# Rescheduled prologue and first-batch weight preparation, a transpose copy moved to VectorE, and a new VectorE step order

A Trainium2 kernel in raw Bass, reviewed for correctness before it was run.

## The reference

~~~python
import numpy as np
import jax
import jax.numpy as jnp
def _softmax(x, axis=-1):
    return jax.nn.softmax(x, axis=axis)
def _gelu(x):
    return jax.nn.gelu(x, approximate=True)
def _silu(x):
    return jax.nn.silu(x)
def _sigmoid(x):
    return jax.nn.sigmoid(x)
def _layernorm(x, axis=-1, eps=1e-05):
    m = jnp.mean(x, axis=axis, keepdims=True)
    v = jnp.var(x, axis=axis, keepdims=True)
    return (x - m) / jnp.sqrt(v + eps)
def _scatter_add(tgt, idx, src, axis=0):
    return tgt.at[idx].add(src)
def _segment_sum(src, seg, n):
    return jax.ops.segment_sum(src, seg, n)
kernel_name = 'mk_seq_postln_d1_jaxref_r8_890d24'
def setup_inputs(seed: int=0):
    np.random.seed(seed)
    _w = jnp.asarray
    def _L0_attn_setup():
        import jax, jax.numpy as jnp
        import numpy as np
        B, S, HID = (2, 256, 256)
        NH, D_NOPE, D_ROPE, D_Q, D_V, LORA = (16, 128, 64, 192, 128, 64)
        SCALE = D_Q ** (-0.5)
        EPS = 1e-06
        def _rms_norm(x, weight, eps=EPS):
            xf = x.astype(jnp.float32)
            var = jnp.mean(xf * xf, axis=-1, keepdims=True)
            return (weight * (xf * jax.lax.rsqrt(var + eps))).astype(x.dtype)
        def _rotate_half(x):
            half = x.shape[-1] // 2
            return jnp.concatenate([-x[..., half:], x[..., :half]], axis=-1)
        key = jax.random.key(seed)
        ks = jax.random.split(key, 5)
        return {'hidden_states': jax.random.normal(ks[0], (B, S, HID), dtype=jnp.float32), 'Wq': jax.random.normal(ks[1], (NH * D_Q, HID), dtype=jnp.float32) * 0.02, 'Wkva': jax.random.normal(ks[2], (LORA + D_ROPE, HID), dtype=jnp.float32) * 0.02, 'kv_a_norm_weight': jnp.ones((LORA,), dtype=jnp.float32), 'Wkvb': jax.random.normal(ks[3], (NH * (D_NOPE + D_V), LORA), dtype=jnp.float32) * 0.02, 'Wo': jax.random.normal(ks[4], (HID, NH * D_V), dtype=jnp.float32) * 0.02, 'cos': jnp.ones((1, D_ROPE), dtype=jnp.float32), 'sin': jnp.zeros((1, D_ROPE), dtype=jnp.float32)}
    _L0_attn_in = _L0_attn_setup()
    def _L0_ffn_setup():
        import jax, jax.numpy as jnp
        import numpy as np
        DIM_IN = 256
        DIM_HIDDEN = 1024
        key = jax.random.key(seed)
        k_x, k_g, k_u, k_d = jax.random.split(key, 4)
        s_in = 1.0 / np.sqrt(DIM_IN)
        s_hid = 1.0 / np.sqrt(DIM_HIDDEN)
        x = jax.random.normal(k_x, (4, 256, DIM_IN), dtype=jnp.float32)
        w_gate = jax.random.uniform(k_g, (DIM_HIDDEN, DIM_IN), jnp.float32, -s_in, s_in)
        w_up = jax.random.uniform(k_u, (DIM_HIDDEN, DIM_IN), jnp.float32, -s_in, s_in)
        w_down = jax.random.uniform(k_d, (DIM_IN, DIM_HIDDEN), jnp.float32, -s_hid, s_hid)
        return {'x': x, 'w_gate': w_gate, 'w_up': w_up, 'w_down': w_down}
    _L0_ffn_in = _L0_ffn_setup()
    _d = {'L0_attn_hidden_states': _L0_attn_in['hidden_states'], 'L0_attn_Wq': _L0_attn_in['Wq'], 'L0_attn_Wkva': _L0_attn_in['Wkva'], 'L0_attn_kv_a_norm_weight': _L0_attn_in['kv_a_norm_weight'], 'L0_attn_Wkvb': _L0_attn_in['Wkvb'], 'L0_attn_Wo': _L0_attn_in['Wo'], 'L0_attn_cos': _L0_attn_in['cos'], 'L0_attn_sin': _L0_attn_in['sin'], 'L0_ffn_w_gate': _L0_ffn_in['w_gate'], 'L0_ffn_w_up': _L0_ffn_in['w_up'], 'L0_ffn_w_down': _L0_ffn_in['w_down']}
    _x0 = _d['L0_attn_hidden_states']
    _d['L0_attn_hidden_states'] = jax.random.normal(jax.random.fold_in(jax.random.key(seed), 1), (8, 256, 256), dtype=_x0.dtype)
    del _x0
    return _d
def reference(L0_attn_hidden_states, L0_attn_Wq, L0_attn_Wkva, L0_attn_kv_a_norm_weight, L0_attn_Wkvb, L0_attn_Wo, L0_attn_cos, L0_attn_sin, L0_ffn_w_gate, L0_ffn_w_up, L0_ffn_w_down):
    def _L0_attn_ref(hidden_states, Wq, Wkva, kv_a_norm_weight, Wkvb, Wo, cos, sin):
        import jax, jax.numpy as jnp
        import numpy as np
        B, S, HID = (2, 256, 256)
        NH, D_NOPE, D_ROPE, D_Q, D_V, LORA = (16, 128, 64, 192, 128, 64)
        SCALE = D_Q ** (-0.5)
        EPS = 1e-06
        def _rms_norm(x, weight, eps=EPS):
            xf = x.astype(jnp.float32)
            var = jnp.mean(xf * xf, axis=-1, keepdims=True)
            return (weight * (xf * jax.lax.rsqrt(var + eps))).astype(x.dtype)
        def _rotate_half(x):
            half = x.shape[-1] // 2
            return jnp.concatenate([-x[..., half:], x[..., :half]], axis=-1)
        b, s, _ = hidden_states.shape
        q = (hidden_states @ Wq.T).reshape(b, s, NH, D_Q).transpose(0, 2, 1, 3)
        q_nope, q_pe = (q[..., :D_NOPE], q[..., D_NOPE:])
        ckv = hidden_states @ Wkva.T
        compressed_kv, k_pe = (ckv[..., :LORA], ckv[..., LORA:])
        k_pe = k_pe.reshape(b, s, 1, D_ROPE).transpose(0, 2, 1, 3)
        kv = _rms_norm(compressed_kv, kv_a_norm_weight) @ Wkvb.T
        kv = kv.reshape(b, s, NH, D_NOPE + D_V).transpose(0, 2, 1, 3)
        k_nope, v = (kv[..., :D_NOPE], kv[..., D_NOPE:])
        q_pe = q_pe * cos + _rotate_half(q_pe) * sin
        k_pe = k_pe * cos + _rotate_half(k_pe) * sin
        q_full = jnp.concatenate([q_nope, q_pe], axis=-1)
        k_full = jnp.concatenate([k_nope, jnp.broadcast_to(k_pe, (b, NH, s, D_ROPE))], axis=-1)
        scores = jnp.einsum('bhqd,bhkd->bhqk', q_full, k_full) * SCALE
        causal = jnp.tril(jnp.ones((s, s), dtype=bool))
        scores = jnp.where(causal, scores, jnp.finfo(scores.dtype).min)
        attn = jax.nn.softmax(scores.astype(jnp.float32), axis=-1).astype(v.dtype)
        out = jnp.einsum('bhqk,bhkd->bhqd', attn, v)
        out = out.transpose(0, 2, 1, 3).reshape(b, s, NH * D_V)
        return out @ Wo.T
    def _L0_ffn_ref(x, w_gate, w_up, w_down):
        import jax, jax.numpy as jnp
        import numpy as np
        DIM_IN = 256
        DIM_HIDDEN = 1024
        gate = jnp.einsum('bsd,hd->bsh', x, w_gate)
        up = jnp.einsum('bsd,hd->bsh', x, w_up)
        gated = jax.nn.silu(gate) * up
        return jnp.einsum('bsh,dh->bsd', gated, w_down)
    x = L0_attn_hidden_states
    x = _layernorm(x + _L0_attn_ref(x, L0_attn_Wq, L0_attn_Wkva, L0_attn_kv_a_norm_weight, L0_attn_Wkvb, L0_attn_Wo, L0_attn_cos, L0_attn_sin), axis=-1)
    x = _layernorm(x + _L0_ffn_ref(x, L0_ffn_w_gate, L0_ffn_w_up, L0_ffn_w_down), axis=-1)
    return x
_drawn_inputs = setup_inputs
def setup_inputs(seed=0):
    import zlib
    import numpy as np
    out = dict(_drawn_inputs(seed))
    spreads = {'L0_attn_kv_a_norm_weight': (1.0, 0.6),
     'L0_attn_cos': (1.0, 0.6),
     'L0_attn_sin': (0.0, 0.8)}
    factors = {'L0_attn_Wq': 8.0}
    for name, (base, spread) in spreads.items():
        noise = np.random.default_rng([zlib.crc32(name.encode()), seed]).standard_normal(out[name].shape)
        drawn = base * np.exp(spread * noise) if base else spread * noise
        out[name] = jnp.asarray(drawn.astype(out[name].dtype))
    for name, factor in factors.items():
        out[name] = (out[name] * factor).astype(out[name].dtype)
    return out
~~~

## The kernel before

This version passed the check below.

Parts that the change does not touch are left out, as marked.

~~~python
from contextlib import ExitStack
import concourse.bass as bass
from concourse import mybir
from concourse.alu_op_type import AluOpType as ALU
F32 = mybir.dt.float32
F32R = mybir.dt.float32r
ACT = mybir.ActivationFunctionType
P = 128
NB, S, HID = 8, 256, 256
NH, NOPE, ROPE, DV, LORA = 16, 128, 64, 128, 64
DQ = NOPE + ROPE
FF = 1024
NT = S // P
NC = HID // P
NP = NH // 2
NJ = FF // P
SCALE = float(DQ) ** -0.5
RMS_EPS = 1e-6
LN_EPS = 1e-5
MASKED = -3.0e38
TOP = 3.4e38
SLOTS = 6
SLOT = 896
READERS = {"WKVA": ("dve",), "XT": ("act",), "CKV": ("act",), "A": ("act", "dve"), "KT": ("act", "dve"),
           "WOT": ("act",), "B": ("act", "dve"), "F": ("act", "dve"), "OUT": ("dve",), "X1T": ("act", "dve"),
           "GU": ("act", "dve"), "DN": ("dve",)}
PROLOGUE = [("XT", 0, "Y"), ("WKVA", 0, "G"), ("CKV", 0, "Y"), ("A", 0, "G"), ("A", 1, "Y"), ("KT", 0, "G"),
            ("A", 2, "Y"), ("F", 0, "G"), ("F", 1, "Y")]
FIRST = [
    ([("WOT", 0, "G"), ("A", 3, "Y")], [("B", 0, "G")]),
    ([("WOT", 1, "Y"), ("A", 4, "G")], [("B", 1, "Y")]),
    ([("WOT", 2, "G"), ("A", 5, "Y")], [("B", 2, "G"), ("XT", 1, "Y")]),
    ([("WOT", 3, "G"), ("A", 6, "Y")], [("B", 3, "G"), ("CKV", 1, "Y")]),
    ([("WOT", 4, "G"), ("A", 7, "Y")], [("CNORM", 1, None), ("B", 4, "G"), ("F", 2, "Y")]),
    ([("WOT", 5, "G"), ("F", 3, "Y")], [("XSPLIT", 1, None), ("B", 5, "G"), ("F", 4, "Y")]),
    ([("WOT", 6, "G"), ("KT", 1, "Y")], [("B", 6, "G"), ("F", 5, "Y"), ("F", 6, "G")]),
    ([("WOT", 7, "Y"), ("F", 7, "G")], [("B", 7, "Y"), ("F", 8, "G"), ("F", 9, "Y")]),
]
REST = [("F", 10, "G"), ("F", 11, "Y")]
MIDDLE = [
    ([("OUTA", 0, None)], [("OUT", 0, "G")]),
    ([("OUT", 1, "Y")], [("XT", 1, "G")]),
    ([("CKV", 1, "Y")], [("X1T", 0, "G")]),
    ([("GU", 0, "Y")], [("CNORM", 1, None), ("GU", 1, "G"), ("GU", 2, "Y")]),
    ([("GU", 3, "G")], [("GU", 4, "Y"), ("GU", 5, "G")]),
    ([("GU", 6, "Y"), ("GU", 7, "G")], [("XSPLIT", 1, None)]),
    ([("KT", 1, "Y")], [("DN", 0, "G")]),
    ([("DN", 1, "Y")], []),
]
OF_NEXT = ("XT", "CKV", "CNORM", "XSPLIT", "KT")
def in_last(s, ahead, behind):
    if s == NP - 2:
        ahead, behind = ahead + behind, []
    if s >= NP - 2:
        ahead = [(kind, arg, {"G": "Y", "Y": "G"}[k]) for kind, arg, k in ahead]
    return tuple([e for e in events if e[0] not in OF_NEXT] for events in (ahead, behind))
LAST = [in_last(s, *events) for s, events in enumerate(MIDDLE)]
EPILOGUE = [("OUTA", 0, None), ("OUT", 0, "S"), ("OUT", 1, "R"),
            ("X1T", 0, "G"), ("GU", 0, "Y"), ("GU", 1, "S"), ("GU", 2, "R"), ("GU", 3, "G"), ("GU", 4, "Y"),
            ("GU", 5, "S"), ("GU", 6, "R"), ("GU", 7, "G"), ("DNA", 0, None), ("DNA", 1, None), ("DN", 0, "Y"),
            ("DN", 1, "S")]
AHEAD = {"middle": 0, "last": 0, "epilogue": NJ - 1}
def in_order(steps):
    return [e for ahead, behind in steps for e in ahead + behind]
DEFERRED = ("A", "WOT", "B", "F", "GU", "OUT", "DN")
LOADS = [e[:2] for e in PROLOGUE + in_order(FIRST) + REST if e[0] in "ABF"]
def layer(nc, x, wq, wkva, norm_w, wkvb, wo, cos, sin, w_gate, w_up, w_down, out):
    with ExitStack() as ctx:
        def sb(name, shape, dt=F32):
            return ctx.enter_context(nc.sbuf_tensor(name, shape, dt))
        def pb(name, shape):
            return ctx.enter_context(nc.psum_tensor(name, shape, F32))
        def sem(name):
            return ctx.enter_context(nc.semaphore(name))
        ident = sb("ident", [P, P])
# ... lines 76 to 129 left out
        h_sum = sb("h_sum", [P, 2, S])
        h_hi = sb("h_hi", [P, NJ, S], F32R)
        h_lo = sb("h_lo", [P, NJ, S], F32R)
        y = sb("y", [P, NT, HID])
        q_ps = pb("q_ps", [P, 2, S])
        s_ps = [pb(f"s_ps{h}", [P, 512]) for h in range(2)]
        t_ps = [pb(f"t_ps{h}", [P, 512]) for h in range(2)]
        o_ps = pb("o_ps", [P, 2, S])
        bank = {"G": pb("g_ps", [P, 512]), "Y": pb("y_ps", [P, 512]), "S": s_ps[0], "R": s_ps[1]}
        x_in_loaded, x_res_loaded, small_loaded = sem("x_in_loaded"), sem("x_res_loaded"), sem("small_loaded")
        wkva_loaded = sem("wkva_loaded")
        slot_loaded = [sem(f"slot_loaded{i}") for i in range(SLOTS)]
        zeroed, ident_ready, mask_ready, rot_ready = (
            sem("zeroed"), sem("ident_ready"), sem("mask_ready"), sem("rot_ready"))
        rope_chain, rope_ready = sem("rope_chain"), sem("rope_ready")
        full = {k: sem(f"{k}_full") for k in bank}
        read = {(k, e): sem(f"{k}_read_by_{e}") for k in bank for e in ("act", "dve")}
        q_done, q_act_ready, q_lo_ready = sem("q_done"), sem("q_act_ready"), sem("q_lo_ready")
        s_done, max_ready, exp_ready, rrow_ready, prob_ready, t_done, pt_hi_ready, pt_lo_ready = (
            [sem(f"{n}{h}") for h in range(2)] for n in (
                "s_done", "max_ready", "exp_ready", "rrow_ready", "prob_ready", "t_done", "pt_hi_ready",
                "pt_lo_ready"))
# ... lines 152 to 161 left out
        def plan():
            now = {("full", k): 0 for k in bank} | {(k, e): 0 for k in bank for e in ("act", "dve")}
            last_use = dict.fromkeys(bank)
            uses = {}
            def add(part, events, slope):
                for kind, arg, k in events:
                    if k is None:
                        continue
                    before = [(e, now[k, e]) for e in ("act", "dve")
                              if last_use[k] and e in READERS[last_use[k]]]
                    now["full", k] += 1
                    for e in READERS[kind]:
                        now[k, e] += 1
                    last_use[k] = kind
                    uses[part, kind, arg] = (k, before, now["full", k], {e: now[k, e] for e in READERS[kind]},
                                             {i: slope(i) for i in now})
            add("prologue", PROLOGUE, lambda i: 0)
            add("first", in_order(FIRST) + REST, lambda i: 0)
            start = dict(now)
            add("middle", in_order(MIDDLE), lambda i: 0)
            growth = {i: now[i] - start[i] for i in now}
            for key, use in uses.items():
                if key[0] == "middle":
                    use[4].update(growth)
            for i in now:
                now[i] = start[i] + growth[i] * (NB - 2)
            add("last", in_order(LAST), lambda i: 0)
            add("epilogue", EPILOGUE, lambda i: 0)
            return uses
        uses = plan()
        class Use:
# ... lines 193 to 204 left out
            def wait_read(self, eng, e):
                eng.wait_ge(read[self.bank, e], self.value(self.after[e], (self.bank, e)))
            @property
            def is_full(self):
# ... lines 209 to 213 left out
        def hold(eng, semaphore, count, passed):
            eng.wait_ge(semaphore, count)
            eng.sem_inc(passed, 1)
        def after(b, s, n):
            return (b, s + n) if s + n < NP else (b + 1, s + n - NP)
        def run(eng, prologue, step, epilogue):
            def steps(of, left=None):
                for b, s, events, part in of:
                    ahead, behind = ([(kind, arg, part, b) for kind, arg, _ in some] for some in events)
                    if part == "middle" and isinstance(b, int):
                        ahead = [(kind, arg, "first", b) for kind, arg, _ in REST] + ahead
                    leave = behind.pop() if behind and behind[-1][0] in DEFERRED else None
                    step(b, s, ahead, behind, leave, left, part)
                    left = leave
                return left
            def left_by_step_0(b):
                kind, arg, _ = MIDDLE[0][1][-1]
                return kind, arg, "middle", b
            prologue()
            steps([(0, s, FIRST[s], "first") for s in range(NP)] + [(1, 0, MIDDLE[0], "middle")])
            with eng.Fori(1, NB - 1) as b:
                steps([(b, s, MIDDLE[s], "middle") for s in range(1, NP)] + [(b + 1, 0, MIDDLE[0], "middle")],
                      left_by_step_0(b))
            left = steps([(NB - 1, s, LAST[s], "last") for s in range(1, NP)], left_by_step_0(NB - 1))
            assert left is None
            epilogue([(kind, arg, "epilogue", NB) for kind, arg, _ in EPILOGUE])
        def with_last(behind, leave):
            return behind + [leave] * bool(leave)
        def follows(b, s, n):
            return not (isinstance(b, int) and b * NP + s + n >= NB * NP)
        a_of = {n: i for i, n in enumerate(LOADS)}
        def slot_of(kind, arg):
            return stage[:, a_of[kind, arg] % SLOTS, :], slot_loaded[a_of[kind, arg] % SLOTS]
        N_DMAS = {"A": 4, "B": 2, "F": 1}
# ... lines 248 to 252 left out
        def _(sp):
            def load_x(b):
                sp.dma_start(x_in[:, :, :], x[b].rearrange("(t p) c -> p t c", p=P)).then_inc(x_in_loaded, 16)
            def load_res(b):
                sp.dma_start(x_res[:, :, :], x[b].rearrange("(t p) c -> p t c", p=P)).then_inc(x_res_loaded, 16)
            def store_y(b):
                sp.wait_ge(y_ready, b + 1)
                sp.dma_start(out[b].rearrange("(t p) c -> p t c", p=P), y[:, :, :]).then_inc(y_free, 16)
            def load_weights(n):
                kind, i = LOADS[n]
                to, loaded = slot_of(kind, i)
                if n >= SLOTS:
                    k, j = LOADS[n - SLOTS]
                    part = "prologue" if ("prologue", k, j) in uses else "first"
                    Use(part, k, j, 0).wait_full(sp)
                if kind == "A":
                    heads = wq.rearrange("(h r) c -> r h c", r=DQ)[:, 2 * i:2 * i + 2, :]
                    kv = wkvb.rearrange("(h r) c -> r h c", r=NOPE + DV)[0:NOPE, 2 * i:2 * i + 2, :]
                    sp.dma_start(to[:, 0:512].rearrange("p (h c) -> p h c", h=2), heads[0:NOPE]).then_inc(loaded, 16)
                    sp.dma_start(to[:, 512:640].rearrange("p (h c) -> p h c", h=2), kv).then_inc(loaded, 16)
                    for h in range(2):
                        sp.dma_start(to[h * ROPE:(h + 1) * ROPE, 640:896], heads[NOPE:DQ, h, :]).then_inc(loaded, 16)
                elif kind == "B":
                    kv = wkvb.rearrange("(h r) c -> r h c", r=NOPE + DV)[NOPE:NOPE + DV, 2 * i:2 * i + 2, :]
                    cols = wo[:, 2 * i * DV:2 * (i + 1) * DV].rearrange("(o p) c -> p o c", p=P)
                    sp.dma_start(to[:, 0:512].rearrange("p (o c) -> p o c", o=2), cols).then_inc(loaded, 16)
                    sp.dma_start(to[:, 512:640].rearrange("p (h c) -> p h c", h=2), kv).then_inc(loaded, 16)
                else:
                    which, jj = divmod(i, 4)
                    if which < 2:
                        w = (w_gate, w_up)[which].rearrange("(j p) c -> p j c", p=P)[:, 2 * jj:2 * jj + 2, :]
                    else:
                        w = w_down[:, 2 * jj * P:2 * (jj + 1) * P].rearrange("(o p) c -> p o c", p=P)
                    sp.dma_start(to[:, 0:512].rearrange("p (j c) -> p j c", j=2), w).then_inc(loaded, 16)
            load_x(0)
            sp.dma_start(wkva_raw[:, :], wkva).then_inc(wkva_loaded, 16)
            for n in range(len(LOADS)):
                load_weights(n)
                if n == 1:
                    Use("prologue", "XT", 0, 0).wait_full(sp)
                    load_x(1)
                if n == 5:
                    load_res(0)
            Use("first", "XT", 1, 0).wait_full(sp)
            load_x(2)
            with sp.Fori(1, NB - 2) as b:
                Use("middle", "OUT", 1, b).wait_read(sp, "dve")
                load_res(b)
                Use("middle", "XT", 1, b).wait_full(sp)
                load_x(b + 2)
                store_y(b - 1)
            Use("middle", "OUT", 1, NB - 2).wait_read(sp, "dve")
            load_res(NB - 2)
            store_y(NB - 3)
            Use("last", "OUT", 1, NB - 1).wait_read(sp, "dve")
            load_res(NB - 1)
            store_y(NB - 2)
# ... lines 310 to 312 left out
        def _(pe):
# ... lines 314 to 324 left out
            def queries(b, s):
# ... lines 326 to 328 left out
                if isinstance(b, int) and b == 0:
                    part = "prologue" if s < 3 else "first"
                    Use(part, "A", s, 0).wait_read(pe, "dve")
                for h in range(2):
                    n = 2 * s + h
# ... lines 334 to 373 left out
            def event(kind, arg, part, b):
                if kind in ("CNORM", "XSPLIT"):
                    return
                if kind == "OUTA":
                    for t in range(2):
                        Use(part, "OUT", t, b).wait_free(pe)
                    pe.wait_ge(ot_ready, done(b - 1, NP // 2 - 1))
                    for t in range(2):
# ... lines 382 to 384 left out
                if kind == "DNA":
                    use = Use(part, "DN", arg, b)
                    use.wait_free(pe)
                    down(b, use.ps, arg, range(AHEAD[part]))
                    return
                use = Use(part, kind, arg, b)
                ps = use.ps
                if kind != "OUT" and (kind != "DN" or AHEAD[part] == 0):
                    use.wait_free(pe)
                if kind == "XT":
                    nb = b + arg
                    pe.wait_ge(x_in_loaded, (nb + 1) * 16)
                    if part == "prologue":
                        pe.wait_ge(ident_ready, 1)
# ... lines 399 to 402 left out
                elif kind == "WKVA":
                    pe.wait_ge(wkva_loaded, 16)
                    pe.wait_ge(rope_ready, 2)
                    for c in range(NC):
                        last = nc.tensor.matmul(ps[:, c * P:(c + 1) * P], wkva_raw[:, c * P:(c + 1) * P],
                                                kfold[:, :, :], start=True, stop=True)
                elif kind == "CKV":
                    Use(part, "XT", arg, b).wait_read(pe, "act")
                    if part == "prologue":
                        Use(part, "WKVA", 0, 0).wait_read(pe, "dve")
                    for t in range(NT):
                        for c in range(NC):
# ... lines 415 to 420 left out
                elif kind == "A":
                    w, loaded = slot_of("A", arg)
                    pe.wait_ge(loaded, slot_count("A", arg))
                    for c in range(NC):
# ... lines 425 to 428 left out
                        last = nc.tensor.matmul(ps[:, c * S + P:(c + 1) * S], w[:, 640 + c * P:640 + (c + 1) * P],
                                                ropet[:, :, :], start=True, stop=True)
                elif kind == "WOT":
                    w, loaded = slot_of("B", arg)
                    pe.wait_ge(loaded, slot_count("B", arg))
                    for h in range(2):
                        for o in range(NC):
                            last = nc.tensor.transpose(ps[:, h * HID + o * P:h * HID + (o + 1) * P],
                                                       w[:, o * 256 + h * P:o * 256 + (h + 1) * P], ident[:, :])
                elif kind == "B":
                    w, _ = slot_of("B", arg)
                    for h in range(2):
                        last = nc.tensor.matmul(ps[:, h * HID:(h + 1) * HID], w[:, 512:640], wot[:, h, :],
                                                start=True, stop=True)
                elif kind == "F":
                    w, loaded = slot_of("F", arg)
                    pe.wait_ge(loaded, slot_count("F", arg))
                    for j in range(2):
                        for c in range(2):
                            at = c * 256 + j * P if arg < 8 else j * 256 + c * P
                            src = j * 256 + c * P if arg < 8 else c * 256 + j * P
                            last = nc.tensor.transpose(ps[:, at:at + P], w[:, src:src + P], ident[:, :])
                elif kind == "X1T":
                    pe.wait_ge(x1_ready, b)
                    for c in range(NC):
# ... lines 454 to 456 left out
                elif kind == "GU":
                    if arg == 0:
                        Use(part, "X1T", 0, b).wait_read(pe, "dve")
                    cols = slice(arg * P, (arg + 1) * P)
                    for g in range(2):
                        for c in range(NC):
                            last = three(ps[:, g * S:(g + 1) * S], ff_hi[g][:, c, cols], ff_lo[g][:, c, cols],
                                         x1t_hi[:, c, :], x1t_lo[:, c, :], c == 0, c == NC - 1)
                elif kind == "OUT":
                    last = project(b, ps, arg, range(NP // 2, NP))
                elif kind == "DN":
                    last = down(b, ps, arg, range(AHEAD[part], NJ))
                last.then_inc(use.is_full, 1)
            def prologue():
                for kind, arg in (("XT", 0), ("WKVA", 0), ("CKV", 0), ("A", 0), ("A", 1)):
                    event(kind, arg, "prologue", 0)
                queries(0, 0)
                event("KT", 0, "prologue", 0)
                event("A", 2, "prologue", 0)
                Use("prologue", "KT", 0, 0).wait_read(pe, "dve")
                scores(0, 0)
                queries(0, 1)
                for j in range(2):
                    event("F", j, "prologue", 0)
            def step(b, s, ahead, behind, leave, left, part):
                transposes(b, s)
                if follows(b, s, 1):
                    if s == NP - 1:
                        Use(part, "KT", 1, b).wait_read(pe, "dve")
                    scores(*after(b, s, 1))
                if follows(b, s, 2):
# ... lines 488 to 498 left out
        def _(act):
            def copy(to, of):
                return nc.scalar.activation(to, of, ACT.Copy)
            def pt_high(b, s, h):
                act.wait_ge(t_done[h], done(b, s))
                copy(pt_hi[:, h, :], t_ps[h][:, 0:3 * P]).then_inc(pt_hi_ready[h], 1)
            def q_parts(b, s):
                act.wait_ge(q_done, done(b, s))
                copy(q0[:, s % 2, :, :], q_ps[:, :, 0:P])
                copy(q1_hi[:, s % 2, :, :], q_ps[:, :, P:S]).then_inc(q_act_ready, 1)
            def exps(b, s, h):
                act.wait_ge(max_ready[h], done(b, s))
                for t, cols in ((0, slice(0, P)), (1, slice(P, 3 * P))):
                    last = nc.scalar.activation(prob[:, h, cols], prob[:, h, cols], ACT.Exp,
# ... lines 513 to 515 left out
            def o_low_half(b, s):
                act.wait_ge(o_done, done(b, s))
                copy(o_low[:, :, :], o_ps[LORA:P, :, :]).then_inc(o_low_ready, 1)
            def event(kind, arg, part, b):
                if kind == "XSPLIT":
                    if part != "prologue":
                        act.wait_ge(q_done, done(b, NP - 1))
                    copy(xt_hi[:, :, :], xt[:, :, :]).then_inc(xt_hi_ready, 1)
                    return
                if kind not in READERS or "act" not in READERS[kind]:
                    return
                use = Use(part, kind, arg, b)
                ps = use.ps
                use.wait_full(act)
                if kind == "XT":
                    last = copy(xt[:, :, :], ps[:, :])
                elif kind == "CKV":
                    copy(ckv[:, :, :], ps[:, 0:NT * P]).then_inc(use.read_by("act"), 1)
                    use.wait_read(act, "act")
                    for t in range(NT):
                        last = nc.scalar.activation(squares[:, t, :], ckv[:, t, 0:LORA], ACT.Square,
                                                    accum_out=ssq[:, t:t + 1])
                    last.then_inc(ssq_ready, 1)
                    return
                elif kind == "KT":
                    copy(kt[:, :], ps[:, 0:P])
                    last = copy(kt_hi[:, :], ps[:, 0:S])
                elif kind == "A":
                    for c in range(NC):
                        last = copy(a_hi[:, c, 2 * arg:2 * arg + 2, :].rearrange("p h (k d) -> p k h d", k=2),
                                    ps[:, c * S:(c + 1) * S].rearrange("p (k h d) -> p k h d", k=2, h=2))
                elif kind == "WOT":
                    last = copy(wot[:, :, :], ps[:, :])
                elif kind == "B":
                    for h in range(2):
                        rows = slice(h * LORA, (h + 1) * LORA)
                        last = copy(b_hi[rows, arg, :], ps[rows, h * HID:(h + 1) * HID])
                elif kind == "F":
                    which, jj = divmod(arg, 4)
                    if which < 2:
                        last = copy(ff_hi[which][:, :, jj * 256:(jj + 1) * 256],
                                    ps[:, :].rearrange("p (c j) -> p c j", c=2))
                    else:
                        last = copy(ff_hi[2][:, 2 * jj:2 * jj + 2, :], ps[:, :])
                elif kind == "X1T":
                    last = copy(x1t_hi[:, :, :], ps[:, :])
                elif kind == "GU":
                    if arg >= 2:
                        Use(part, "GU", arg - 2, b).wait_read(act, "dve")
                    last = nc.scalar.activation(act_g[:, arg % 2, :], ps[:, 0:S], ACT.Tanh, scale=0.5)
                last.then_inc(use.read_by("act"), 1)
            def prologue():
                for to, of in ((cosb, cos), (sinb, sin)):
                    act.dma_start(to[:, :], of.partition_broadcast(P)).then_inc(small_loaded, 16)
                act.dma_start(normw[:, :], norm_w.rearrange("(a n) -> a n", a=1).partition_broadcast(P))\
                   .then_inc(small_loaded, 16)
                event("XT", 0, "prologue", 0)
                Use("prologue", "XT", 0, 0).wait_read(act, "act")
                event("XSPLIT", 0, "prologue", 0)
                for kind, arg in (("CKV", 0), ("A", 0), ("A", 1)):
                    event(kind, arg, "prologue", 0)
                q_parts(0, 0)
                event("KT", 0, "prologue", 0)
                event("A", 2, "prologue", 0)
                for h in range(2):
                    exps(0, 0, h)
                q_parts(0, 1)
                for j in range(2):
                    event("F", j, "prologue", 0)
            def step(b, s, ahead, behind, leave, left, part):
                for h in range(2):
                    pt_high(b, s, h)
                if follows(b, s, 1):
                    for h in range(2):
                        exps(*after(b, s, 1), h)
# ... lines 591 to 602 left out
        def _(dve):
            tt, stt = nc.vector.tensor_tensor, nc.vector.scalar_tensor_tensor
            def low(to, of, high):
                return tt(to, of, high.bitcast(F32), ALU.subtract)
            def pt_low(b, s, h):
                dve.wait_ge(pt_hi_ready[h], done(b, s))
                low(pt_lo[:, h, :], t_ps[h][:, 0:3 * P], pt_hi[:, h, :]).then_inc(pt_lo_ready[h], 1)
            def maxima(b, s, h):
# ... lines 611 to 615 left out
                last.then_inc(max_ready[h], 1)
            def row_reciprocals(b, s, h):
                dve.wait_ge(exp_ready[h], done(b, s))
                nc.vector.reciprocal(rrow[:, h, :], rowsum[:, h, :]).then_inc(rrow_ready[h], 1)
            def q_low(b, s):
                dve.wait_ge(q_act_ready, done(b, s))
                low(q1_lo[:, s % 2, :, :], q_ps[:, :, P:S], q1_hi[:, s % 2, :, :]).then_inc(q_lo_ready, 1)
            def o_add(b, s):
# ... lines 624 to 628 left out
                last.then_inc(o_sum_ready, 1)
            def ln_sum(n, residual, t, use):
                use.wait_full(dve)
                tt(res[:, t, :], use.ps[:, 0:HID], residual[:, t, :], ALU.add).then_inc(use.read_by("dve"), 1)
                use.wait_read(dve, "dve")
                last = nc.vector.bn_stats(stats[:, t, :], res[:, t, :])
                if t < NT - 1:
# ... lines 636 to 641 left out
                dve.wait_ge(ln_chain, n * 2 + 2)
                nc.vector.tensor_scalar(vareps[:, :], moments[:, :, 1], LN_EPS, None, ALU.add).then_inc(vareps_ready, 1)
            def ln_scale(n, to, ready):
                dve.wait_ge(rstd_ready, n + 1)
                for t in range(NT):
                    last = nc.vector.tensor_scalar(to[:, t, :], res[:, t, :], moments[:, t, 0:1], rstd[:, t:t + 1],
                                                   ALU.subtract, ALU.mult)
                last.then_inc(ready, 1)
            def ln2_scale(f):
                dve.wait_ge(y_free, f * 16 + 16)
                ln_scale(f * 2 + 1, y, y_ready)
            def event(kind, arg, part, b):
                if kind == "XSPLIT":
                    dve.wait_ge(xt_hi_ready, b + arg + 1)
                    low(xt_lo[:, :, :], xt[:, :, :], xt_hi[:, :, :]).then_inc(xt_lo_ready, 1)
                elif kind == "CNORM":
                    dve.wait_ge(rms_ready, b + arg + 1)
                    for t in range(NT):
                        last = stt(ckv[:, t, 0:LORA], ckv[:, t, 0:LORA], rms[:, t:t + 1], normw[:, :], ALU.mult,
                                   ALU.mult)
                    last.then_inc(c_ready, 1)
                elif kind == "CKV":
                    dve.wait_ge(ssq_ready, b + arg + 1)
                    nc.vector.tensor_scalar(msq[:, :], ssq[:, :], 1.0 / LORA, RMS_EPS, ALU.mult, ALU.add)\
                      .then_inc(msq_ready, 1)
                elif kind == "OUT":
                    if arg == 0:
                        dve.wait_ge(x_res_loaded, b * 16)
                        if part == "epilogue":
                            dve.wait_ge(y_ready, NB - 1)
                    ln_sum((b - 1) * 2, x_res, arg, Use(part, kind, arg, b))
                elif kind == "DN":
                    if arg == 0:
                        dve.wait_ge(x1_ready, b)
                    ln_sum((b - 1) * 2 + 1, x1, arg, Use(part, kind, arg, b))
                if kind not in ("WKVA", "A", "KT", "B", "F", "X1T", "GU"):
                    return
                use = Use(part, kind, arg, b)
                ps = use.ps
                if kind == "WKVA":
                    use.wait_full(dve)
                    last = nc.vector.tensor_copy(wkvat[:, :, :], ps[:, 0:NC * P])
                else:
                    use.wait_read(dve, "act")
                if kind == "KT":
                    last = low(kt_lo[:, :], ps[:, 0:S], kt_hi[:, :])
                elif kind == "A":
                    for c in range(NC):
                        last = low(a_lo[:, c, 2 * arg:2 * arg + 2, :].rearrange("p h (k d) -> p k h d", k=2),
                                   ps[:, c * S:(c + 1) * S].rearrange("p (k h d) -> p k h d", k=2, h=2),
                                   a_hi[:, c, 2 * arg:2 * arg + 2, :].rearrange("p h (k d) -> p k h d", k=2))
                elif kind == "B":
# ... lines 694 to 696 left out
                elif kind == "F":
# ... lines 698 to 702 left out
                    else:
                        last = low(ff_lo[2][:, 2 * jj:2 * jj + 2, :], ps[:, :].rearrange("p (j c) -> p j c", j=2),
                                   ff_hi[2][:, 2 * jj:2 * jj + 2, :])
                elif kind == "X1T":
                    last = low(x1t_lo[:, :, :], ps[:, :].rearrange("p (c s) -> p c s", c=NC), x1t_hi[:, :, :])
                elif kind == "GU":
                    i = arg % 2
                    stt(act_g[:, i, :], act_g[:, i, :], 1.0, ps[:, 0:S], ALU.add, ALU.mult).then_inc(gated, 1)
                    dve.wait_ge(gated, (b - 1) * NJ + (arg + 1))
                    if arg >= 2:
                        dve.wait_ge(h_ready, (b - 1) * NJ + (arg - 1))
                    last = stt(h_sum[:, i, :], act_g[:, i, :], 0.5, ps[:, S:2 * S], ALU.mult, ALU.mult)
                last.then_inc(use.read_by("dve"), 1)
            def prologue():
                dve.wait_ge(small_loaded, 16 * 3)
                dve.wait_ge(ident_ready, 1)
                dve.wait_ge(rot_ready, 2)
                for k in range(2):
                    tt(rot[:, k, :], rot[:, k, :], sinb[:, :], ALU.mult)
                    last = tt(ropet[:, k, :], cosb[:, :], ident[:, k * ROPE:(k + 1) * ROPE], ALU.mult)
                last.then_inc(rope_chain, 1)
                dve.wait_ge(rope_chain, 1)
                tt(ropet[:, :, :], ropet[:, :, :], rot[:, :, :], ALU.add).then_inc(rope_ready, 1)
                nc.vector.tensor_copy(kfold[:, 0, :], ident[:, 0:LORA])
                dve.wait_ge(rope_ready, 1)
                nc.vector.tensor_copy(kfold[:, 1, :], ropet[:, 1, :]).then_inc(rope_ready, 1)
                event("WKVA", 0, "prologue", 0)
                for kind, arg in (("XSPLIT", 0), ("CKV", 0), ("A", 0), ("CNORM", 0), ("A", 1)):
                    event(kind, arg, "prologue", 0)
                q_low(0, 0)
                event("KT", 0, "prologue", 0)
                event("A", 2, "prologue", 0)
                dve.wait_ge(mask_ready, 1)
                for h in range(2):
                    maxima(0, 0, h)
                for h in range(2):
                    row_reciprocals(0, 0, h)
                q_low(0, 1)
                for j in range(2):
                    event("F", j, "prologue", 0)
            def step(b, s, ahead, behind, leave, left, part):
                for h in range(2):
                    pt_low(b, s, h)
                if follows(b, s, 1):
                    for h in range(2):
                        maxima(*after(b, s, 1), h)
                if left:
                    event(*left)
                if s == 0 and not isinstance(b, int):
                    ln2_scale(b - 2)
                if s == 2 and part != "first":
                    ln_scale((b - 1) * 2, x1, x1_ready)
                if follows(b, s, 1):
                    for h in range(2):
                        row_reciprocals(*after(b, s, 1), h)
                if follows(b, s, 2):
                    q_low(*after(b, s, 2))
                for e in ahead:
                    event(*e)
                o_add(b, s)
                for e in behind:
                    event(*e)
            def epilogue(events):
                ln2_scale(NB - 2)
                for e in events:
                    event(*e)
                    if e[:2] == ("OUT", NT - 1):
                        ln_scale((NB - 1) * 2, x1, x1_ready)
                ln2_scale(NB - 1)
            run(dve, prologue, step, epilogue)
        @block.gpsimd
        def _(pool):
            def keep(to, of):
                return nc.gpsimd.tensor_scalar(to, of, 1.0, 1.0, ALU.mult, ALU.mult)
            def normalise(b, s, h):
# ... lines 778 to 782 left out
            def o_split(b, s):
                pool.wait_ge(o_sum_ready, done(b, s))
                if not (isinstance(b, int) and b == 0):
                    if s == 0:
                        pool.wait_ge(out_half, b)
                    if s == NP // 2:
                        Use("middle", "OUT", 1, b).wait_full(pool)
                pool.sem_inc(pool_passed, 1)
                keep(ot_hi[:, s, :], o_sum[:, :]).then_inc(ot_hi_ready, 1)
# ... lines 792 to 803 left out
            def event(kind, arg, part, b):
# ... lines 805 to 811 left out
                elif kind == "GU":
                    Use(part, kind, arg, b).wait_read(pool, "dve")
                    pool.sem_inc(pool_passed, 1)
                    keep(h_hi[:, arg, :], h_sum[:, arg % 2, :]).then_inc(h_hi_ready, 1)
# ... lines 816 to 818 left out
            def prologue():
# ... lines 820 to 837 left out
                for h in range(2):
                    normalise(0, 0, h)
            def step(b, s, ahead, behind, leave, left, part):
                if follows(b, s, 1):
                    for h in range(2):
# ... lines 843 to 856 left out
_INS = ["L0_attn_hidden_states", "L0_attn_Wq", "L0_attn_Wkva", "L0_attn_kv_a_norm_weight", "L0_attn_Wkvb",
        "L0_attn_Wo", "L0_attn_cos", "L0_attn_sin", "L0_ffn_w_gate", "L0_ffn_w_up", "L0_ffn_w_down"]
def kernel(**inputs):
# ... lines 860 to 865 left out
    for name in _INS:
        a = _np.ascontiguousarray(inputs[name])
        arrays[f"in_{name}_dram"] = a
        args.append(nc.dram_tensor(f"in_{name}_dram", a.shape, _mybir.dt.from_np(a.dtype), kind="ExternalInput").ap())
    out = nc.dram_tensor("out_dram", (NB, S, HID), _mybir.dt.float32, kind="ExternalOutput").ap()
# ... lines 871 to 873 left out
~~~

## The change

The change shortens the start of the kernel and balances ScalarE against VectorE. The prologue builds the first key transpose earlier, in score bank S. The `WOT` evacuation moves to VectorE, and the feed-forward weight splits are spread over the first batch so that the `REST` tail disappears. Each VectorE step starts the next maxima before the second head's low part, `XSPLIT` runs earlier in its step, and the norm weight gets its own load semaphore.

~~~diff
--- before.py
+++ after.py
@@ -21,30 +21,29 @@
 TOP = 3.4e38
 SLOTS = 6
 SLOT = 896
 READERS = {"WKVA": ("dve",), "XT": ("act",), "CKV": ("act",), "A": ("act", "dve"), "KT": ("act", "dve"),
-           "WOT": ("act",), "B": ("act", "dve"), "F": ("act", "dve"), "OUT": ("dve",), "X1T": ("act", "dve"),
+           "WOT": ("dve",), "B": ("act", "dve"), "F": ("act", "dve"), "OUT": ("dve",), "X1T": ("act", "dve"),
            "GU": ("act", "dve"), "DN": ("dve",)}
-PROLOGUE = [("XT", 0, "Y"), ("WKVA", 0, "G"), ("CKV", 0, "Y"), ("A", 0, "G"), ("A", 1, "Y"), ("KT", 0, "G"),
-            ("A", 2, "Y"), ("F", 0, "G"), ("F", 1, "Y")]
+PROLOGUE = [("XT", 0, "Y"), ("WKVA", 0, "G"), ("CKV", 0, "Y"), ("A", 0, "G"), ("KT", 0, "S"), ("A", 1, "Y"),
+            ("A", 2, "G"), ("F", 0, "Y"), ("F", 1, "G")]
 FIRST = [
-    ([("WOT", 0, "G"), ("A", 3, "Y")], [("B", 0, "G")]),
-    ([("WOT", 1, "Y"), ("A", 4, "G")], [("B", 1, "Y")]),
-    ([("WOT", 2, "G"), ("A", 5, "Y")], [("B", 2, "G"), ("XT", 1, "Y")]),
-    ([("WOT", 3, "G"), ("A", 6, "Y")], [("B", 3, "G"), ("CKV", 1, "Y")]),
-    ([("WOT", 4, "G"), ("A", 7, "Y")], [("CNORM", 1, None), ("B", 4, "G"), ("F", 2, "Y")]),
-    ([("WOT", 5, "G"), ("F", 3, "Y")], [("XSPLIT", 1, None), ("B", 5, "G"), ("F", 4, "Y")]),
-    ([("WOT", 6, "G"), ("KT", 1, "Y")], [("B", 6, "G"), ("F", 5, "Y"), ("F", 6, "G")]),
-    ([("WOT", 7, "Y"), ("F", 7, "G")], [("B", 7, "Y"), ("F", 8, "G"), ("F", 9, "Y")]),
+    ([("WOT", 0, "Y"), ("A", 3, "G")], [("B", 0, "Y"), ("F", 2, "G")]),
+    ([("WOT", 1, "Y"), ("A", 4, "G")], [("B", 1, "Y"), ("F", 3, "G")]),
+    ([("WOT", 2, "Y"), ("A", 5, "G")], [("B", 2, "Y"), ("XT", 1, "G")]),
+    ([("WOT", 3, "Y"), ("A", 6, "G")], [("B", 3, "Y"), ("CKV", 1, "G")]),
+    ([("WOT", 4, "Y"), ("A", 7, "G")], [("CNORM", 1, None), ("B", 4, "Y"), ("F", 4, "G")]),
+    ([("XSPLIT", 1, None), ("WOT", 5, "Y"), ("F", 5, "G")], [("B", 5, "Y"), ("F", 6, "G")]),
+    ([("WOT", 6, "Y"), ("KT", 1, "G")], [("B", 6, "Y"), ("F", 7, "G"), ("F", 8, "Y")]),
+    ([("WOT", 7, "G"), ("F", 9, "Y")], [("B", 7, "G"), ("F", 10, "Y"), ("F", 11, "G")]),
 ]
-REST = [("F", 10, "G"), ("F", 11, "Y")]
 MIDDLE = [
     ([("OUTA", 0, None)], [("OUT", 0, "G")]),
     ([("OUT", 1, "Y")], [("XT", 1, "G")]),
     ([("CKV", 1, "Y")], [("X1T", 0, "G")]),
     ([("GU", 0, "Y")], [("CNORM", 1, None), ("GU", 1, "G"), ("GU", 2, "Y")]),
     ([("GU", 3, "G")], [("GU", 4, "Y"), ("GU", 5, "G")]),
-    ([("GU", 6, "Y"), ("GU", 7, "G")], [("XSPLIT", 1, None)]),
+    ([("XSPLIT", 1, None), ("GU", 6, "Y"), ("GU", 7, "G")], []),
     ([("KT", 1, "Y")], [("DN", 0, "G")]),
     ([("DN", 1, "Y")], []),
 ]
 OF_NEXT = ("XT", "CKV", "CNORM", "XSPLIT", "KT")
@@ -62,9 +61,9 @@
 AHEAD = {"middle": 0, "last": 0, "epilogue": NJ - 1}
 def in_order(steps):
     return [e for ahead, behind in steps for e in ahead + behind]
 DEFERRED = ("A", "WOT", "B", "F", "GU", "OUT", "DN")
-LOADS = [e[:2] for e in PROLOGUE + in_order(FIRST) + REST if e[0] in "ABF"]
+LOADS = [e[:2] for e in PROLOGUE + in_order(FIRST) if e[0] in "ABF"]
 def layer(nc, x, wq, wkva, norm_w, wkvb, wo, cos, sin, w_gate, w_up, w_down, out):
     with ExitStack() as ctx:
         def sb(name, shape, dt=F32):
             return ctx.enter_context(nc.sbuf_tensor(name, shape, dt))
@@ -135,10 +134,10 @@
         s_ps = [pb(f"s_ps{h}", [P, 512]) for h in range(2)]
         t_ps = [pb(f"t_ps{h}", [P, 512]) for h in range(2)]
         o_ps = pb("o_ps", [P, 2, S])
         bank = {"G": pb("g_ps", [P, 512]), "Y": pb("y_ps", [P, 512]), "S": s_ps[0], "R": s_ps[1]}
-        x_in_loaded, x_res_loaded, small_loaded = sem("x_in_loaded"), sem("x_res_loaded"), sem("small_loaded")
-        wkva_loaded = sem("wkva_loaded")
+        x_in_loaded, x_res_loaded, rope_loaded = sem("x_in_loaded"), sem("x_res_loaded"), sem("rope_loaded")
+        wkva_loaded, normw_loaded = sem("wkva_loaded"), sem("normw_loaded")
         slot_loaded = [sem(f"slot_loaded{i}") for i in range(SLOTS)]
         zeroed, ident_ready, mask_ready, rot_ready = (
             sem("zeroed"), sem("ident_ready"), sem("mask_ready"), sem("rot_ready"))
         rope_chain, rope_ready = sem("rope_chain"), sem("rope_ready")
@@ -175,9 +174,9 @@
                     last_use[k] = kind
                     uses[part, kind, arg] = (k, before, now["full", k], {e: now[k, e] for e in READERS[kind]},
                                              {i: slope(i) for i in now})
             add("prologue", PROLOGUE, lambda i: 0)
-            add("first", in_order(FIRST) + REST, lambda i: 0)
+            add("first", in_order(FIRST), lambda i: 0)
             start = dict(now)
             add("middle", in_order(MIDDLE), lambda i: 0)
             growth = {i: now[i] - start[i] for i in now}
             for key, use in uses.items():
@@ -219,10 +218,8 @@
         def run(eng, prologue, step, epilogue):
             def steps(of, left=None):
                 for b, s, events, part in of:
                     ahead, behind = ([(kind, arg, part, b) for kind, arg, _ in some] for some in events)
-                    if part == "middle" and isinstance(b, int):
-                        ahead = [(kind, arg, "first", b) for kind, arg, _ in REST] + ahead
                     leave = behind.pop() if behind and behind[-1][0] in DEFERRED else None
                     step(b, s, ahead, behind, leave, left, part)
                     left = leave
                 return left
@@ -436,8 +433,9 @@
                             last = nc.tensor.transpose(ps[:, h * HID + o * P:h * HID + (o + 1) * P],
                                                        w[:, o * 256 + h * P:o * 256 + (h + 1) * P], ident[:, :])
                 elif kind == "B":
                     w, _ = slot_of("B", arg)
+                    Use(part, "WOT", arg, 0).wait_read(pe, "dve")
                     for h in range(2):
                         last = nc.tensor.matmul(ps[:, h * HID:(h + 1) * HID], w[:, 512:640], wot[:, h, :],
                                                 start=True, stop=True)
                 elif kind == "F":
@@ -467,12 +465,12 @@
                 elif kind == "DN":
                     last = down(b, ps, arg, range(AHEAD[part], NJ))
                 last.then_inc(use.is_full, 1)
             def prologue():
-                for kind, arg in (("XT", 0), ("WKVA", 0), ("CKV", 0), ("A", 0), ("A", 1)):
+                event("XT", 0, "prologue", 0)
+                for kind, arg in (("WKVA", 0), ("CKV", 0), ("A", 0), ("KT", 0), ("A", 1)):
                     event(kind, arg, "prologue", 0)
                 queries(0, 0)
-                event("KT", 0, "prologue", 0)
                 event("A", 2, "prologue", 0)
                 Use("prologue", "KT", 0, 0).wait_read(pe, "dve")
                 scores(0, 0)
                 queries(0, 1)
@@ -543,10 +541,8 @@
                 elif kind == "A":
                     for c in range(NC):
                         last = copy(a_hi[:, c, 2 * arg:2 * arg + 2, :].rearrange("p h (k d) -> p k h d", k=2),
                                     ps[:, c * S:(c + 1) * S].rearrange("p (k h d) -> p k h d", k=2, h=2))
-                elif kind == "WOT":
-                    last = copy(wot[:, :, :], ps[:, :])
                 elif kind == "B":
                     for h in range(2):
                         rows = slice(h * LORA, (h + 1) * LORA)
                         last = copy(b_hi[rows, arg, :], ps[rows, h * HID:(h + 1) * HID])
@@ -565,18 +561,17 @@
                     last = nc.scalar.activation(act_g[:, arg % 2, :], ps[:, 0:S], ACT.Tanh, scale=0.5)
                 last.then_inc(use.read_by("act"), 1)
             def prologue():
                 for to, of in ((cosb, cos), (sinb, sin)):
-                    act.dma_start(to[:, :], of.partition_broadcast(P)).then_inc(small_loaded, 16)
+                    act.dma_start(to[:, :], of.partition_broadcast(P)).then_inc(rope_loaded, 16)
                 act.dma_start(normw[:, :], norm_w.rearrange("(a n) -> a n", a=1).partition_broadcast(P))\
-                   .then_inc(small_loaded, 16)
+                   .then_inc(normw_loaded, 16)
                 event("XT", 0, "prologue", 0)
                 Use("prologue", "XT", 0, 0).wait_read(act, "act")
                 event("XSPLIT", 0, "prologue", 0)
-                for kind, arg in (("CKV", 0), ("A", 0), ("A", 1)):
+                for kind, arg in (("CKV", 0), ("A", 0), ("KT", 0), ("A", 1)):
                     event(kind, arg, "prologue", 0)
                 q_parts(0, 0)
-                event("KT", 0, "prologue", 0)
                 event("A", 2, "prologue", 0)
                 for h in range(2):
                     exps(0, 0, h)
                 q_parts(0, 1)
@@ -654,8 +649,10 @@
                 if kind == "XSPLIT":
                     dve.wait_ge(xt_hi_ready, b + arg + 1)
                     low(xt_lo[:, :, :], xt[:, :, :], xt_hi[:, :, :]).then_inc(xt_lo_ready, 1)
                 elif kind == "CNORM":
+                    if part == "prologue":
+                        dve.wait_ge(normw_loaded, 16)
                     dve.wait_ge(rms_ready, b + arg + 1)
                     for t in range(NT):
                         last = stt(ckv[:, t, 0:LORA], ckv[:, t, 0:LORA], rms[:, t:t + 1], normw[:, :], ALU.mult,
                                    ALU.mult)
@@ -673,15 +670,18 @@
                 elif kind == "DN":
                     if arg == 0:
                         dve.wait_ge(x1_ready, b)
                     ln_sum((b - 1) * 2 + 1, x1, arg, Use(part, kind, arg, b))
-                if kind not in ("WKVA", "A", "KT", "B", "F", "X1T", "GU"):
+                if kind not in ("WKVA", "WOT", "A", "KT", "B", "F", "X1T", "GU"):
                     return
                 use = Use(part, kind, arg, b)
                 ps = use.ps
                 if kind == "WKVA":
                     use.wait_full(dve)
                     last = nc.vector.tensor_copy(wkvat[:, :, :], ps[:, 0:NC * P])
+                elif kind == "WOT":
+                    use.wait_full(dve)
+                    last = nc.vector.tensor_copy(wot[:, :, :], ps[:, :])
                 else:
                     use.wait_read(dve, "act")
                 if kind == "KT":
                     last = low(kt_lo[:, :], ps[:, 0:S], kt_hi[:, :])
@@ -713,9 +713,9 @@
                         dve.wait_ge(h_ready, (b - 1) * NJ + (arg - 1))
                     last = stt(h_sum[:, i, :], act_g[:, i, :], 0.5, ps[:, S:2 * S], ALU.mult, ALU.mult)
                 last.then_inc(use.read_by("dve"), 1)
             def prologue():
-                dve.wait_ge(small_loaded, 16 * 3)
+                dve.wait_ge(rope_loaded, 16 * 2)
                 dve.wait_ge(ident_ready, 1)
                 dve.wait_ge(rot_ready, 2)
                 for k in range(2):
                     tt(rot[:, k, :], rot[:, k, :], sinb[:, :], ALU.mult)
@@ -726,12 +726,11 @@
                 nc.vector.tensor_copy(kfold[:, 0, :], ident[:, 0:LORA])
                 dve.wait_ge(rope_ready, 1)
                 nc.vector.tensor_copy(kfold[:, 1, :], ropet[:, 1, :]).then_inc(rope_ready, 1)
                 event("WKVA", 0, "prologue", 0)
-                for kind, arg in (("XSPLIT", 0), ("CKV", 0), ("A", 0), ("CNORM", 0), ("A", 1)):
+                for kind, arg in (("XSPLIT", 0), ("CKV", 0), ("CNORM", 0), ("A", 0), ("KT", 0), ("A", 1)):
                     event(kind, arg, "prologue", 0)
                 q_low(0, 0)
-                event("KT", 0, "prologue", 0)
                 event("A", 2, "prologue", 0)
                 dve.wait_ge(mask_ready, 1)
                 for h in range(2):
                     maxima(0, 0, h)
@@ -740,26 +739,31 @@
                 q_low(0, 1)
                 for j in range(2):
                     event("F", j, "prologue", 0)
             def step(b, s, ahead, behind, leave, left, part):
-                for h in range(2):
-                    pt_low(b, s, h)
+                pt_low(b, s, 0)
                 if follows(b, s, 1):
                     for h in range(2):
                         maxima(*after(b, s, 1), h)
+                pt_low(b, s, 1)
                 if left:
                     event(*left)
                 if s == 0 and not isinstance(b, int):
                     ln2_scale(b - 2)
                 if s == 2 and part != "first":
                     ln_scale((b - 1) * 2, x1, x1_ready)
                 if follows(b, s, 1):
-                    for h in range(2):
-                        row_reciprocals(*after(b, s, 1), h)
+                    row_reciprocals(*after(b, s, 1), 0)
+                for e in ahead:
+                    if e[0] == "WOT":
+                        event(*e)
+                if follows(b, s, 1):
+                    row_reciprocals(*after(b, s, 1), 1)
                 if follows(b, s, 2):
                     q_low(*after(b, s, 2))
                 for e in ahead:
-                    event(*e)
+                    if e[0] != "WOT":
+                        event(*e)
                 o_add(b, s)
                 for e in behind:
                     event(*e)
             def epilogue(events):
~~~

## The check

The check is the build for the chip, then a run in the instruction-level simulator with its race detector on. The run must end, and the outputs must be finite and agree with the reference within bounds. The ways it can end:

A. it passes
B. a data race: two accesses to the same memory (SBUF, PSUM or DRAM) that nothing orders, a PSUM bank conflict among them
C. a semaphore race: a wait that different increments can meet, or an increment or clear that is not ordered with a wait and can change what the wait sees
D. deadlock or hang: instructions wait on each other for ever, whether the build finds the cycle, the simulator stops, or the run times out
E. NaN or inf turns up in an output or on the way
F. wrong values: finite, but they differ from the reference by more than the check allows
G. a read of memory that was never written or still holds another tile's data, or an access out of bounds
H. the build refuses the kernel: no space, an operand or instruction that the hardware rules do not allow, or a check of the builder such as low-precision accumulation
I. the chip stops the program with an error

## The review, before the run

**Prologue `KT` in bank S.** `KT` is the first use of `s_ps[0]`, so its `before` list is empty. ScalarE reads it, then VectorE after `use.wait_read(dve, "act")`. PE keeps `Use("prologue", "KT", 0, 0).wait_read(pe, "dve")` before `scores(0, 0)`. The epilogue's first S use now waits for act 1 and dve 1, both long met. S has zero growth in the middle loop.

**Prologue cycles.** PE runs A0, KT, A1, and KT needs the normalised `ckv`. VectorE runs CKV, CNORM, A0, KT, so CNORM needs the squares, `rms_ready` and `normw_loaded`. Nothing it waits for comes from A0. ScalarE uses the same order: A0, KT, A1.

**`wot`, single buffer.** VectorE writes it after `use.wait_full(dve)` of WOT i+1. PE issues that event after the matmuls of B i, and VectorE has already evacuated B i. PE reads it after the added `Use(part, "WOT", arg, 0).wait_read(pe, "dve")`. WOT i and B i also share a bank, so `wait_free` covers the same order. ScalarE returns early because `READERS["WOT"]` no longer names it, and the plan counts follow `READERS`. The 3-D from 2-D `tensor_copy` has a precedent in `wkvat`.

**Bank order.** Per bank, the engines follow the plan. In step 6, G carries F6 (left over), KT1, F7, while Y carries WOT6, B6, F8. In step 7, G carries WOT7, B7, F11, while Y carries F8 (left over), F9, F10. Taking WOT before XSPLIT in step 5 is harmless, since XSPLIT has no bank. F10 on Y and F11 on G end the part, so OUT 0 and OUT 1 wait for both readers of both. That covers every `ff_hi`, `ff_lo` and `b_hi` write before use.

**Slots.** There are 28 loads. B0 to B7 are numbers 6, 9, 12, 14, 16, 19, 21, 25. WOT i therefore needs events 0, 3, 6, 8, 10, 13, 15, 19 full: A0, F0, B0, A4, F3, A6, A7, B5. PE has issued each of these before that WOT; F3 is the deferred event of step 1. The last load, F11, needs event 21, B6. No cycle exists, and a slot is refilled only after its last PE reader.

**VectorE step order; least trust.** `maxima(b, s+1, 1)` now overwrites `prob[:, 1, :]` before `pt_low(b, s, 1)`, whose wait used to show that head 1's transposes had finished. The remaining order is `s_done[1]` of the next step. PE issues `scores(*after(b, s, 1))` after `transposes(b, s)`, and matmuls complete in program order, so the transposes' reads are over. The earlier `rowsum` and `rrow` uses are ordered by the previous step's reciprocal and by the same PE chain. Nothing visible makes scores wait for `pt_lo_ready` of the current step, so no cycle appears. The bodies of `scores` and `transposes` are not shown.

**WOT between the reciprocals.** VectorE waits there for PE's WOT. That follows scores and queries, which need only the previous step's low parts. The second reciprocal is delayed but not blocked.

**`XSPLIT` ahead.** ScalarE waits for `q_done` at `done(b, NP - 1)`. PE issues `queries(b, 7)` in step 5 before its ahead events, and A7 was read in step 4. VectorE writes `xt_lo` after `xt_hi_ready`, so both halves follow the last query read.

**DMA semaphores.** `rope_loaded` gets two increments of 16 and is awaited at 32. `normw_loaded` gets 16, awaited before the first CNORM. No wait can be met by a partial mixture.

**Removal of `REST`.** On VectorE, F11 is deferred into step (1, 0) as `left`. OUT 0 remains what `left_by_step_0` returns, so the loop entry agrees.

**Numerics.** WOT stays an fp32 copy, and no arithmetic changes.

Chances: A 0.83, B 0.05, C 0.02, D 0.05, E 0.01, F 0.02, G 0.01, H 0.01, I 0.00.

Forecast: A

## The result

The version passed the check.

## Why

The version passed with the race detector on, so every access that the run covered was ordered. The printed lines explain the riskiest places, with some bodies left out.

**Maxima before the second low part.** VectorE now runs `maxima(*after(b, s, 1), h)` for both heads before `pt_low(b, s, 1)`. That call's `dve.wait_ge(pt_hi_ready[h], done(b, s))` used to show that head 1's transposes were over. `exps` works in place on `prob[:, h, cols]`, which suggests that `maxima` fills `prob`; its body is left out.

PE's `step` begins with `transposes(b, s)` and only then issues `scores(*after(b, s, 1))`. The Trainium skill, on the page "PSUM — Partial Sum Buffer", states that matmuls start and complete in program order. So a finished score means that the older transposes have read their input. Had PE issued scores first, maxima could have overwritten probabilities still to be transposed (not run).

**`wot` on VectorE.** It is one buffer, written eight times. The copy waits with `use.wait_full(dve)`, and PE issues transposes i+1 after the matmuls of B i, so the old contents are finished with. For the new contents PE has `Use(part, "WOT", arg, 0).wait_read(pe, "dve")`. WOT i and B i are also neighbours in one bank, so B's `use.wait_free(pe)` asks for the same read.

Three edits had to agree: `READERS`, the added VectorE branch, and the VectorE list that now contains `"WOT"`. The deleted ScalarE branch was already out of reach, because ScalarE returns when `READERS` does not name `"act"`. Without the list entry, VectorE would return with no increment, and PE, next in that bank, would wait for ever (not run).

**WOT taken early by VectorE.** Among the events, the early loop only passes `XSPLIT`, which has no bank, in step 5. In every other first-batch step WOT already led its list, so the order of reads in each bank is the planned one.

**Bank S in the prologue.** `("KT", 0, "S")` puts the transpose in `s_ps[0]`, where `scores(0, 0)` soon writes. `Use("prologue", "KT", 0, 0).wait_read(pe, "dve")` stands before that call, and VectorE's read waits for ScalarE's.

**`XSPLIT` ahead.** ScalarE waits for `q_done` at `done(b, NP - 1)`. PE issues `queries(b, 7)` in step 5, so the wait can be met there. Suppose it stood in first-batch step 4, ahead of A7. In code order ScalarE's wait comes first, its A7 read next, and PE's queries in step 5 last. ScalarE would wait for those queries, they for VectorE's read of A7, and that for the ScalarE read behind the wait (not run).

**Slots and counts.** There are 28 loads over 6 slots; load n waits for event n − 6. B7 is load 25 and waits for event 19, B5; F11 is load 27 and waits for event 21, B6. PE reaches both earlier. F11, deferred out of step 7 on VectorE, runs there as `left` in step (1, 0), so the plan and the engines agree without `REST`.

**Split load semaphores.** `rope_loaded` receives 32 and is awaited at 32. `normw_loaded` receives 16 and is awaited before the first use of `normw`.

The evidence does not settle which hidden waits matter in `scores`, `transposes` and the Pool prologue, nor whether the schedule is faster. No run with a part left out is shown.

## On a chip

The order of maxima after the earlier transposes uses TensorE's in-order completion, which the PSUM page of the Trainium skill states for the hardware. Nothing shown measures the new schedule on a chip: the gain in time, and the accuracy of ScalarE's activation tables there, stay open.

## The review in hindsight

The forecast was right. The step that decided it was the search for a replacement for the lost `pt_low` wait: "PE issues `scores(*after(b, s, 1))` after `transposes(b, s)`, and matmuls complete in program order". It also put its least trust there, and said that the bodies of `scores` and `transposes` are not shown. The numbered slot list and the check of the bank order covered two other ways to hang.

One step was firmer than the visible lines allow. "Nothing it waits for comes from A0", said of CNORM moved ahead of A0 on VectorE, depends on who raises `rms_ready`. That producer and the order of the Pool prologue are in lines left out. The run's end shows that no such cycle exists, but the printed code alone does not.

## What to carry to other kernels

When an instruction moves ahead of a wait, list what that wait proved for other buffers as well as its own, and find another line that still proves it. TensorE's program order can serve where the awaited increment is attached to the later matmul itself, because its matmuls complete in order. When a copy moves to another engine, check together the reader table, the branch removed, the branch added and the consumer's wait. When a load order changes, recount which event frees each slot and confirm that it is issued before the event that needs the new data.
